# A change to a kernel

A Trainium2 kernel in Tile for eight cores. Each change is traced through the code before it is run; then its result is given, and at the end why.

## The inputs

From the reference program:

~~~python
kernel_name = 'mk_xattn_ffn_d1_seqx_r2_866993'
~~~

The reference program's inputs, by name, type and shape, before any split over the cores:

~~~text
x: bfloat16 [8, 512, 512]
ctx_1024: bfloat16 [8, 77, 512]
L0_xattn_Wq: bfloat16 [512, 512]
L0_xattn_bq: bfloat16 [512]
L0_xattn_Wk: bfloat16 [512, 512]
L0_xattn_bk: bfloat16 [512]
L0_xattn_Wv: bfloat16 [512, 512]
L0_xattn_bv: bfloat16 [512]
L0_ffn_W_qkv: bfloat16 [512, 1536]
L0_ffn_b_qkv: bfloat16 [1536]
L0_ffn_W_gate: bfloat16 [512, 8]
L0_ffn_b_gate: bfloat16 [8]
L0_ffn_W_experts: bfloat16 [8, 512, 512]
L0_ffn_b_experts: bfloat16 [8, 512]
~~~

## The kernel

This version passes the check below.

~~~python
import concourse.bass as bass
from concourse import mybir
from concourse.libnrt import (
    PhysicalAddress,
    get_dma_mask_from_physical,
    logical_to_physical_core_id,
)
from concourse.masks import make_identity
BF = mybir.dt.bfloat16
F32 = mybir.dt.float32
ACT = mybir.ActivationFunctionType
OP = mybir.AluOpType
AX = mybir.AxisListType
ENG = mybir.EngineType
GROUP = [list(range(8))]
CORES = ("core_a", "core_b", "hbm")
D, S, E, H, NE = 512, 512, 77, 16, 8
EPS = 1e-5
def input_shard_spec():
    return {"x": (CORES, None, None), "ctx_1024": (CORES, None, None), "L0_xattn_Wk": (CORES, None)}
BOUND = 60.0
def fallback(tc, nc, psum, wk, att, q2T, k2T, vaug, blk, ident, scale):
    qm = wk.tile([128, 128], BF, name="fqm", bufs=1)
    mx = wk.tile([128, 1], F32, name="fmx", bufs=1)
    pr = wk.tile([128, S], BF, name="fpr", bufs=1)
    pT = wk.tile([128, 4, 128], BF, name="fpT", bufs=1)
    ri = wk.tile([128, 1], F32, name="fri", bufs=1)
    with tc.For_i(0, 4, 1) as qt, tc.For_i(0, 4, 1) as g:
        for j in range(4):
            sc = psum.tile([128, S], F32, name="fsc", tag="sc")
            tp = psum.tile([128, 4, 128], BF, name="ftp", tag="po0")
            po = psum.tile([128, 33], F32, name="fpo", tag="po1")
            nc.vector.tensor_scalar(qm[:], q2T[:, bass.ds(g, 1), bass.ds(qt * 128, 128)].squeeze(1), blk[:, j : j + 1], None, OP.mult)
            nc.tensor.matmul(sc[:], qm[:], k2T[:, bass.ds(g, 1), :].squeeze(1), start=True, stop=True)
            nc.vector.tensor_reduce(mx[:], sc[:], axis=AX.X, op=OP.max)
            nc.vector.tensor_scalar(mx[:], mx[:], -scale, None, OP.mult)
            nc.scalar.activation(pr[:], sc[:], ACT.Exp, bias=mx[:], scale=scale)
            for kt in range(4):
                nc.tensor.transpose(tp[:, kt, :], pr[:, kt * 128 : (kt + 1) * 128], ident[:])
            nc.vector.tensor_copy(pT[:], tp[:])
            for kt in range(4):
                nc.tensor.matmul(
                    po[:], pT[:, kt, :], vaug[:, kt, bass.ds(g * 4 + j, 1), :].squeeze(1), start=(kt == 0), stop=(kt == 3)
                )
            nc.vector.reciprocal(ri[:], po[:, 32:33])
            nc.vector.tensor_scalar(
                att[:, bass.ds(qt, 1), bass.ds(g * 128 + j * 32, 32)].squeeze(1), po[:, 0:32], ri[:], None, OP.mult
            )
def kernel(tc, ins, outs):
    nc = tc.nc
    out = outs[0]
    x_d = ins["x"][0]
    ext_d = ins["ctx_1024"][0]
    def wt(ap):
        return ap.rearrange("(t p) f -> p t f", p=128)
    with (
        tc.sbuf_pool(name="const", bufs=1) as cst,
        tc.sbuf_pool(name="wts", bufs=1) as wp,
        tc.sbuf_pool(name="act", bufs=1) as ap_,
        tc.sbuf_pool(name="work", bufs=2) as wk,
        tc.sbuf_pool(name="es", bufs=3) as esp,
    ):
        x = ap_.tile([128, 4, D], BF, name="x")
        xr = wt(x_d)
        wq = wp.tile([128, 4, D], BF, name="wq")
        wks = wp.tile([64, D], BF, name="wks")
        ext = wp.tile([E, D], BF, name="ext")
        wv = wp.tile([128, 4, D], BF, name="wv")
        wqkv = wp.tile([128, 4, 3 * D], BF, name="wqkv")
        wg = wp.tile([128, 4, NE], BF, name="wg")
        we = wp.tile([128, NE, 4, D], BF, name="we")
        rows = wp.tile([12, 128], BF, name="rows")
        bvb = cst.tile([128, D], BF, name="bvb")
        bv2b = cst.tile([128, D], BF, name="bv2b")
        bgb = cst.tile([128, NE], BF, name="bgb")
        bex = cst.tile([NE, D], BF, name="bex")
        ident = cst.tile([128, 128], BF, name="ident")
        make_identity(nc, ident[:])
        nc.gpsimd.dma_start(out=rows[0:4, :], in_=ins["L0_xattn_bq"][:].rearrange("(a b) -> a b", b=128))
        wq_d = wt(ins["L0_xattn_Wq"][:, :])
        nc.sync.dma_start(out=wks[:], in_=ins["L0_xattn_Wk"][:, :])
        nc.scalar.dma_start(out=wq[:, 0, :], in_=wq_d[:, 0, :])
        for a in range(1, 4):
            nc.sync.dma_start(out=wq[:, a, :], in_=wq_d[:, a, :])
        for t in range(4):
            nc.sync.dma_start(out=x[:, t, :], in_=xr[:, t, :])
        nc.gpsimd.dma_start(out=rows[4:12, :], in_=ins["L0_ffn_b_qkv"][0 : 2 * D].rearrange("(a b) -> a b", b=128))
        nc.sync.dma_start(out=ext[:], in_=ext_d)
        nc.sync.dma_start(out=wv[:], in_=wt(ins["L0_xattn_Wv"][:, :]))
        zt = cst.tile([128, S], BF, name="zt")
        nc.vector.memset(zt[:], 0.0)
        negh = cst.tile([128, 4], F32, name="negh")
        nc.vector.memset(negh[:], -0.5)
        iota8 = cst.tile([128, NE], F32, name="iota8")
        nc.gpsimd.iota(iota8[:], pattern=[[1, NE]], base=0, channel_multiplier=0, allow_small_or_imprecise_dtypes=True)
        blk = cst.tile([128, 4], F32, name="blk")
        nc.gpsimd.memset(blk[:], 1.0)
        nc.gpsimd.affine_select(
            out=blk[:], in_=blk[:], pattern=[[-32, 4]], base=0, channel_multiplier=1, compare_op=OP.is_ge, fill=0.0
        )
        nc.gpsimd.affine_select(
            out=blk[:], in_=blk[:], pattern=[[32, 4]], base=31, channel_multiplier=-1, compare_op=OP.is_ge, fill=0.0
        )
        ones = cst.tile([128, 1], F32, name="ones")
        nc.gpsimd.memset(ones[:], 1.0)
        oneb = cst.tile([128, 1], BF, name="oneb")
        nc.gpsimd.memset(oneb[:], 1.0)
        mine = wp.tile([128, 5, 64], BF, name="mine")
        nc.gpsimd.memset(mine[:, 4, :], 0.0)
        every = wp.tile([128, 5, 8, 64], BF, name="every")
        vaug = ap_.tile([128, 4, H, 33], BF, name="vaug")
        nc.gpsimd.memset(vaug[:, :, :, 32:33], 1.0)
        dmy = cst.tile([128, 1], F32, name="dmy")
        xb = ap_.tile([128, 4, D], BF, name="xb", tag="xb")
        x1 = ap_.tile([128, 4, D], BF, name="x1")
        h = ap_.tile([128, 4, D], BF, name="h", tag="h")
        hT = ap_.tile([128, 4, S], BF, name="hT")
        h2 = ap_.tile([128, 4, D], BF, name="h2")
        h2T = ap_.tile([128, 4, S], BF, name="h2T")
        x1b = ap_.tile([128, 4, D], BF, name="x1b", tag="xb")
        att = ap_.tile([128, 4, D], BF, name="att", tag="vtok")
        q2T = ap_.tile([128, 4, S], BF, name="q2T", tag="qT")
        k2T = ap_.tile([128, 4, S], BF, name="k2T", tag="h")
        hs = ap_.tile([128, NE, 4, S], BF, name="hs", tag="hs")
        cb = ap_.tile([128, NE, S], BF, name="cb")
        cT = wk.tile([NE, 4, 128], BF, name="cT", bufs=1)
        flag = wk.tile([1, 1], mybir.dt.int32, name="flag", bufs=1)
        with tc.manual_schedule(engines={ENG.PE, ENG.Activation, ENG.DVE, ENG.Pool, ENG.SP}):
            with tc.psum_pool(name="psA", bufs=1) as psA:
                def tpt():
                    return psA.tile([128, 4, 128], BF, name="tp", tag="tp", bufs=2)
                def mmt():
                    return psA.tile([128, S], F32, name="mm", tag="mm", bufs=4)
                nc.scalar.activation(dmy[:], zt[:, 0:1], ACT.Exp)
                st = wk.tile([128, 4, 6], F32, name="st", bufs=1)
                mv = wk.tile([128, 4, 2], F32, name="mv", bufs=1)
                sd = wk.tile([128, 4], F32, name="sd", bufs=1)
                rs = wk.tile([128, 4], F32, name="rs", bufs=1)
                extT = wp.tile([128, 4, E], BF, name="extT")
                bT = cst.tile([128, 12], F32, name="bT")
                bqT = cst.tile([128, 4], BF, name="bqT")
                def bn(t):
                    nc.vector.bn_stats(st[:, t, :], x[:, t, :])
                def agg(t):
                    nc.vector.bn_aggr(mv[:, t, :], st[:, t, :])
                def rstd1(q):
                    nc.vector.tensor_scalar(sd[:, q], mv[:, q, 1], EPS, None, OP.add)
                    rstd(q)
                def rstd(q):
                    nc.gpsimd.tensor_tensor(rs[:, q], sd[:, q], negh[:, q], OP.pow)
                xs = wk.tile([128, 4], F32, name="xs", bufs=1)
                sq = wk.tile([128, 4], F32, name="sq", bufs=1)
                def sum3():
                    jk = wk.tile([128, D], BF, name="jk")
                    nc.scalar.activation(jk[:], x[:, 3, :], ACT.Copy, accum_out=xs[:, 3:4])
                def sq3():
                    jk = wk.tile([128, D], BF, name="jk")
                    nc.scalar.activation(
                        jk[:], x[:, 3, :], ACT.Square, bias=xs[:, 3:4], scale=-float(D), accum_out=sq[:, 3:4]
                    )
                def var3():
                    nc.vector.tensor_scalar(sd[:, 2:3], mv[:, 2, 1:2], EPS, None, OP.add)
                    nc.vector.tensor_scalar(mv[:, 3, 0:1], xs[:, 3:4], 1.0 / D, None, OP.mult)
                    nc.vector.tensor_scalar(sd[:, 3:4], sq[:, 3:4], 1.0 / D**3, EPS, OP.mult, OP.add)
                def norm(t):
                    nc.vector.tensor_scalar(
                        h[:, t, :], x[:, t, :], mv[:, t, 0:1], rs[:, t : t + 1], OP.subtract, OP.mult
                    )
                def warm(n, wu=None):
                    if wu is None:
                        wu = mmt()
                    for _ in range(n):
                        nc.tensor.matmul(wu[:], zt[:, :128], zt[:], start=True, stop=True)
                    return wu
                def transp(src, dstT, t, dve=False):
                    tp = tpt()
                    for c in range(4):
                        nc.tensor.transpose(tp[:, c, :], src[:, t, c * 128 : (c + 1) * 128], ident[:])
                    (nc.vector.tensor_copy if dve else nc.scalar.copy)(dstT[:, :, t * 128 : (t + 1) * 128], tp[:])
                warm(5)
                wqT = ap_.tile([128, 4, D], BF, name="wqT", tag="vtok")
                wkT = wp.tile([128, 4, 64], BF, name="wkT")
                vext = wk.tile([E, D], BF, name="vext", bufs=1)
                def wk_tr():
                    tp = tpt()
                    for hh in range(4):
                        nc.tensor.transpose(tp[:, hh, :64], wks[:, hh * 128 : (hh + 1) * 128], ident[:64, :64])
                    nc.scalar.copy(wkT[:], tp[:, :, :64])
                def wq_tr(a, dve=False):
                    tp = psA.tile([128, 4, 128], BF, name="tpm", tag="mm", bufs=4)
                    for hh in range(4):
                        nc.tensor.transpose(tp[:, hh, :], wq[:, a, hh * 128 : (hh + 1) * 128], ident[:])
                    (nc.vector.tensor_copy if dve else nc.scalar.copy)(wqT[:, :, a * 128 : (a + 1) * 128], tp[:])
                def v_tok(t, dve=False):
                    pv = mmt()
                    for a in range(4):
                        nc.tensor.matmul(
                            pv[:], hT[:, a, t * 128 : (t + 1) * 128], wv[:, a, :], start=(a == 0), stop=(a == 3)
                        )
                    (nc.vector.tensor_copy if dve else nc.scalar.copy)(vtok[:, t, :], pv[:])
                wk_tr()
                wq_tr(0)
                wq_tr(1, True)
                tpb = psA.tile([128, 12], BF, name="tpb", tag="ss", bufs=2)
                nc.tensor.transpose(tpb[:, 0:4], rows[0:4, :], ident[:4, :4])
                nc.vector.tensor_copy(bqT[:], tpb[:, 0:4])
                wq_tr(2)
                bn(0)
                agg(0)
                rstd1(slice(0, 1))
                wq_tr(3)
                pb_ = psA.tile([1, 64], F32, name="pb_", tag="ss", bufs=2)
                for hh in range(4):
                    nc.tensor.matmul(pb_[:], bqT[:, hh : hh + 1], wkT[:, hh, :], start=(hh == 0), stop=(hh == 3))
                nc.scalar.copy(mine[0:1, 4, :], pb_[:])
                pm_ = psA.tile([128, 4, 64], F32, name="pm_", tag="ss", bufs=2)
                for a in range(4):
                    for hh in range(4):
                        nc.tensor.matmul(
                            pm_[:, a, :], wqT[:, hh, a * 128 : (a + 1) * 128], wkT[:, hh, :],
                            start=(hh == 0), stop=(hh == 3),
                        )
                nc.scalar.copy(mine[:, 0:4, :], pm_[:])
                vtok = ap_.tile([128, 4, D], BF, name="vtok", tag="vtok")
                with tc.collective(replica_groups=GROUP, shared_outs=[every[:]], sems=1) as cc0:
                    cc0.remote_dma_broadcast_einops(every[:], mine[:], remote_sem=cc0.sems[0], repeat="R p a j -> S p a R j")
                    bn(1)
                    agg(1)
                    rstd1(slice(1, 2))
                    norm(0)
                    warm(3)
                    sum3()
                    transp(h, hT, 0)
                    bn(2)
                    sq3()
                    agg(2)
                    norm(1)
                    tp = tpt()
                    for a in range(4):
                        nc.tensor.transpose(tp[:, a, :E], ext[:, a * 128 : (a + 1) * 128], ident[:E, :E])
                    nc.scalar.copy(extT[:], tp[:, :, :E])
                    v_tok(0)
                    var3()
                    rstd(slice(2, 4))
                    transp(h, hT, 1, dve=True)
                    norm(2)
                    norm(3)
                    tpb2 = psA.tile([128, 12], BF, name="tpb2", tag="ss", bufs=2)
                    nc.tensor.transpose(tpb2[:], rows[:], ident[:12, :12])
                    nc.scalar.copy(bT[:], tpb2[:])
                    pe_ = mmt()
                    for a in range(4):
                        nc.tensor.matmul(pe_[:E, :], extT[:, a, :], wv[:, a, :], start=(a == 0), stop=(a == 3))
                    nc.scalar.copy(vext[:], pe_[:E, :])
                    cc0.wait_inc(cc0.sems[0], 16, acquire=[every[:]])
                pbt = psA.tile([128, 4], F32, name="pbt", tag="ss", bufs=2)
                for c in range(4):
                    nc.tensor.matmul(
                        pbt[:, c : c + 1], every[0:1, 4, 2 * c : 2 * c + 2, :].rearrange("p r j -> p (r j)"), oneb[0:1, :], start=True, stop=True
                    )
                bpT = wk.tile([128, 4], F32, name="bpT", bufs=1)
                nc.vector.tensor_copy(bpT[:], pbt[:])
                fence = nc.dram_tensor("fence", [128, 4], F32)
                nc.sync.dma_start(out=fence[:, :], in_=bpT[:])
                nc.sync.dma_start(out=bvb[:], in_=ins["L0_xattn_bv"][:].partition_broadcast(128))
                wqkv_d = wt(ins["L0_ffn_W_qkv"][:, :])
                for j in (2, 1, 0):
                    nc.sync.dma_start(out=wqkv[:, :, j * D : (j + 1) * D], in_=wqkv_d[:, :, j * D : (j + 1) * D])
                nc.sync.dma_start(out=wg[:], in_=wt(ins["L0_ffn_W_gate"][:, :]))
                nc.sync.dma_start(out=bgb[:], in_=ins["L0_ffn_b_gate"][:].partition_broadcast(128))
                nc.sync.dma_start(out=bv2b[:], in_=ins["L0_ffn_b_qkv"][2 * D : 3 * D].partition_broadcast(128))
                nc.sync.dma_start(out=bex[:], in_=ins["L0_ffn_b_experts"][:, :])
                for e in range(NE):
                    nc.sync.dma_start(out=we[:, e], in_=wt(ins["L0_ffn_W_experts"][e]))
                pT = ap_.tile([128, 4, S], BF, name="pT", tag="qT")
                prod = ap_.tile([128, 4, S], BF, name="prod", tag="hs")
                def p_mm(c, i):
                    q = slice(256 * i, 256 * i + 256)
                    pp = mmt()
                    for a in range(4):
                        nc.tensor.matmul(
                            pp[:, :256], every[:, a, 2 * c : 2 * c + 2, :].rearrange("p r j -> p (r j)"), hT[:, a, q],
                            start=(a == 0), stop=(a == 3),
                        )
                    if (c, i) == (3, 1):
                        nc.vector.tensor_scalar(pT[:, c, q], pp[:, :256], bpT[:, c : c + 1], None, OP.add)
                    else:
                        nc.scalar.activation(pT[:, c, q], pp[:, :256], ACT.Identity, bias=bpT[:, c : c + 1])
                    nc.vector.tensor_tensor(prod[:, c, q], pT[:, c, q], hT[:, c, q], OP.mult)
                nm = wk.tile([128, 4], F32, name="nm", bufs=1)
                ee = wk.tile([128, 4, E + 1], BF, name="ee", bufs=1)
                ssum = wk.tile([128, 4], F32, name="ssum", bufs=1)
                rr = wk.tile([128, 4], F32, name="rr", bufs=1)
                dg = wk.tile([128, 4, 128], BF, name="dg", bufs=1)
                eT = wk.tile([E, 4, 128], BF, name="eT", bufs=1)
                def s_mm(i):
                    ps = psA.tile([128, 2, E + 1], F32, name="ps_s", tag="ss", bufs=2)
                    for u in range(2):
                        q = slice((2 * i + u) * 128, (2 * i + u + 1) * 128)
                        for c in range(4):
                            nc.tensor.matmul(ps[:, u, :E], pT[:, c, q], extT[:, c, :], start=(c == 0), stop=(c == 3))
                    for u in range(2):
                        q = slice((2 * i + u) * 128, (2 * i + u + 1) * 128)
                        for c in range(4):
                            nc.tensor.matmul(
                                ps[:, u, E : E + 1], prod[:, c, q], oneb[:], start=(c == 0), stop=(c == 3)
                            )
                    nc.vector.tensor_reduce(nm[:, 2 * i : 2 * i + 2], ps[:], axis=AX.X, op=OP.max, negate=True)
                    return ps
                def exps(i, ps):
                    for u in range(2):
                        t = 2 * i + u
                        nc.scalar.activation(
                            ee[:, t, :], ps[:, u, :], ACT.Exp, bias=nm[:, t : t + 1], accum_out=ssum[:, t : t + 1]
                        )
                def e_tr(i, eng):
                    tp = tpt()
                    for t in (2 * i, 2 * i + 1):
                        nc.tensor.transpose(tp[:E, t % 2, :], ee[:, t, :E], ident[:])
                    nc.vector.tensor_copy(eT[:, 2 * i : 2 * i + 2, :], tp[:E, 0:2, :])
                    for t in (2 * i, 2 * i + 1):
                        eng.tensor_scalar(dg[:, t, :], ident[:], ee[:, t, E : E + 1], None, OP.mult)
                    nc.vector.reciprocal(rr[:, 2 * i : 2 * i + 2], ssum[:, 2 * i : 2 * i + 2])
                for t in range(4):
                    nc.gpsimd.tensor_tensor(xb[:, t, :], x[:, t, :], bvb[:], OP.add)
                p_mm(0, 0)
                transp(h, hT, 2)
                transp(h, hT, 3, dve=True)
                for c in range(1, 4):
                    p_mm(c, 0)
                p_mm(0, 1)
                p_mm(1, 1)
                ps0 = s_mm(0)
                p_mm(2, 1)
                exps(0, ps0)
                p_mm(3, 1)
                v_tok(1)
                e_tr(0, nc.vector)
                ps1 = s_mm(1)
                exps(1, ps1)
                lg = wk.tile([128, 4, NE], F32, name="lg", bufs=1)
                def x1_mm(t, px=None):
                    if px is None:
                        px = mmt()
                    nc.tensor.matmul(px[:], dg[:, t, :], vtok[:, t, :], start=True, stop=False)
                    nc.tensor.matmul(px[:], eT[:, t, :], vext[:], start=False, stop=True)
                    return px
                def x1_ev(t, px):
                    nc.vector.scalar_tensor_tensor(
                        x1[:, t, :], px[:], rr[:, t : t + 1], xb[:, t, :], OP.mult, OP.add,
                        accum_out=xs[:, t : t + 1],
                    )
                def x1_stat(t):
                    jk = wk.tile([128, D], BF, name="jk")
                    nc.scalar.activation(
                        jk[:], x1[:, t, :], ACT.Square, bias=xs[:, t : t + 1], scale=-float(D), accum_out=sq[:, t : t + 1]
                    )
                def x1_var(i):
                    q = slice(2 * i, 2 * i + 2)
                    nc.vector.tensor_scalar(sd[:, q], sq[:, q], 1.0 / D**3, EPS, OP.mult, OP.add)
                    rstd(q)
                    nc.vector.tensor_scalar(xs[:, q], xs[:, q], -1.0 / D, None, OP.mult)
                def x1_norm(t):
                    nc.vector.tensor_scalar(
                        h2[:, t, :], x1[:, t, :], xs[:, t : t + 1], rs[:, t : t + 1], OP.add, OP.mult
                    )
                def x1_bn(t):
                    nc.vector.bn_stats(st[:, t, :], x1[:, t, :])
                def x1_bn_norm(t):
                    nc.vector.tensor_scalar(
                        h2[:, t, :], x1[:, t, :], mv[:, t, 0:1], rs[:, t : t + 1], OP.subtract, OP.mult
                    )
                def gate_mm(i):
                    pg = psA.tile([128, 2, NE], F32, name="pg", tag="ss", bufs=2)
                    for t in (2 * i, 2 * i + 1):
                        for a in range(4):
                            nc.tensor.matmul(
                                pg[:, t % 2, :], h2T[:, a, t * 128 : (t + 1) * 128], wg[:, a, :],
                                start=(a == 0), stop=(a == 3),
                            )
                    return pg
                def gate_ev(i, pg):
                    nc.vector.tensor_tensor(
                        lg[:, 2 * i : 2 * i + 2, :], pg[:], bgb[:].unsqueeze(1).to_broadcast([128, 2, NE]), OP.add
                    )
                def v_ops(pool, t, eng):
                    cell = {}
                    def mm(a):
                        if a == 0:
                            cell["pv"] = pool.tile(
                                [128, D], F32, name="pv2", tag="mm" if pool is psA else "pm", bufs=4 if pool is psA else 2
                            )
                        nc.tensor.matmul(
                            cell["pv"][:], h2T[:, a, t * 128 : (t + 1) * 128], wqkv[:, a, 2 * D :],
                            start=(a == 0), stop=(a == 3),
                        )
                        if a == 3:
                            src = cell["pv"][:].rearrange("p (h d) -> p h d", d=32)
                            if eng is nc.scalar:
                                eng.copy(vaug[:, t, :, 0:32], src)
                            else:
                                eng.tensor_copy(vaug[:, t, :, 0:32], src)
                    return [(lambda a=a: mm(a)) for a in range(4)]
                mq = wk.tile([128, 2, 4], F32, name="mq", bufs=1)
                def qk_ops(pool, c, j, lo=0, hi=S):
                    cell = {}
                    def mm(a):
                        if a == 0:
                            cell["pq"] = pool.tile(
                                [128, S], F32, name="pq2", tag="mm" if pool is psA else "pm", bufs=4 if pool is psA else 2
                            )
                        pq = cell["pq"]
                        nc.tensor.matmul(
                            pq[:, lo:hi], wqkv[:, a, j * D + c * 128 : j * D + (c + 1) * 128], h2T[:, a, lo:hi],
                            start=(a == 0), stop=(a == 3),
                        )
                        if a == 3 and pool is not psA:
                            qk_ev(c, j, pq, lo, hi)
                    return cell, [(lambda a=a: mm(a)) for a in range(4)]
                def qk_ev_act(c, j, pq, lo, hi):
                    nc.scalar.activation(
                        (q2T, k2T)[j][:, c, lo:hi], pq[:, lo:hi], ACT.Identity, bias=bT[:, 4 + 4 * j + c : 5 + 4 * j + c]
                    )
                def qk_ev(c, j, pq, lo, hi):
                    nc.vector.tensor_scalar(
                        (q2T, k2T)[j][:, c, lo:hi], pq[:, lo:hi], bT[:, 4 + 4 * j + c : 5 + 4 * j + c], None, OP.add
                    )
                def qk_abs(c, j):
                    nc.vector.tensor_reduce(
                        mq[:, j, c : c + 1], (q2T, k2T)[j][:, c, :], axis=AX.X, op=OP.max, apply_absolute_value=True
                    )
                px = [x1_mm(0), x1_mm(1)]
                x1_ev(0, px[0])
                x1_stat(0)
                x1_ev(1, px[1])
                x1_stat(1)
                v_tok(2, dve=True)
                e_tr(1, nc.gpsimd)
                v_tok(3)
                px += [x1_mm(2), x1_mm(3)]
                x1_var(0)
                x1_norm(0)
                x1_norm(1)
                x1_ev(2, px[2])
                x1_ev(3, px[3])
                transp(h2, h2T, 0)
                x1_stat(2)
                x1_stat(3)
                transp(h2, h2T, 1, dve=True)
                x1_var(1)
                for f in v_ops(psA, 0, nc.vector):
                    f()
                for j in (1, 0):
                    cell, fs = qk_ops(psA, 0, j, 0, 256)
                    for f in fs:
                        f()
                    qk_ev_act(0, j, cell["pq"], 0, 256)
                x1_norm(2)
                x1_norm(3)
                vf = v_ops(psA, 1, nc.vector)
                for f in vf[:2]:
                    f()
                transp(h2, h2T, 2)
                transp(h2, h2T, 3, dve=True)
                vf[2]()
                vf[3]()
                cell, fs = qk_ops(psA, 0, 0, 256, 512)
                for f in fs:
                    f()
                qk_ev_act(0, 0, cell["pq"], 256, 512)
                pg0 = gate_mm(0)
                pg1 = gate_mm(1)
                gate_ev(0, pg0)
                gate_ev(1, pg1)
                for t in range(4):
                    nc.gpsimd.tensor_tensor(x1b[:, t, :], x1[:, t, :], bv2b[:], OP.add)
            m8 = wk.tile([128, 4, NE], F32, name="m8", bufs=1)
            i8 = wk.tile([128, 4, NE], mybir.dt.uint32, name="i8", bufs=1)
            i8f = wk.tile([128, 4, 2], F32, name="i8f", bufs=1)
            ge = wk.tile([128, 4, NE], F32, name="ge", bufs=1)
            gs = wk.tile([128, 4], F32, name="gs", bufs=1)
            k0 = wk.tile([128, 4, NE], F32, name="k0", bufs=1)
            k1 = wk.tile([128, 4, NE], F32, name="k1", bufs=1)
            comb = wk.tile([128, 4, NE], BF, name="comb", bufs=1)
            def gate_top():
                for t in range(4):
                    nc.vector.max(m8[:, t, :], lg[:, t, :])
                nc.vector.tensor_tensor(ge[:], lg[:], m8[:, :, 0:1].to_broadcast([128, 4, NE]), OP.subtract)
                for t in range(4):
                    nc.vector.max_index(i8[:, t, :], m8[:, t, :], lg[:, t, :])
                nc.vector.tensor_copy(i8f[:], i8[:, :, 0:2])
                iob = iota8[:].unsqueeze(1).to_broadcast([128, 4, NE])
                nc.vector.tensor_tensor(k0[:], iob, i8f[:, :, 0:1].to_broadcast([128, 4, NE]), OP.is_equal)
                nc.vector.tensor_tensor(k1[:], iob, i8f[:, :, 1:2].to_broadcast([128, 4, NE]), OP.is_equal)
                nc.vector.tensor_tensor(k0[:], k0[:], k1[:], OP.add)
            def gate_exp():
                nc.scalar.activation(ge[:], ge[:], ACT.Exp)
            def gate_comb():
                nc.vector.tensor_reduce(gs[:], ge[:], axis=AX.X, op=OP.add)
                nc.vector.reciprocal(gs[:], gs[:])
                nc.vector.tensor_tensor(k0[:], k0[:], ge[:], OP.mult)
                nc.vector.tensor_tensor(comb[:], k0[:], gs[:].unsqueeze(2).to_broadcast([128, 4, NE]), OP.mult)
            def gate_rest(pool):
                tp = pool.tile([128, 4, 128], BF, name="ctp", tag="pm", bufs=2)
                for t in range(4):
                    nc.tensor.transpose(tp[:NE, t, :], comb[:, t, :], ident[:])
                nc.vector.tensor_copy(cT[:], tp[:NE])
                cdram = nc.dram_tensor("cdram", [NE, S], BF)
                nc.sync.dma_start(out=cdram[:, :], in_=cT[:].rearrange("e t s -> e (t s)"))
                for lo, hi in ((0, 2), (2, NE)):
                    nc.sync.dma_start(
                        out=cb[:, lo:hi, :],
                        in_=cdram[lo:hi, :].rearrange("e s -> (e s)").partition_broadcast(128).rearrange(
                            "p (e s) -> p e s", s=S
                        ),
                    )
            def hs_ev(e):
                nc.vector.tensor_tensor(hs[:, e], h2T[:], cb[:, e, :].unsqueeze(1).to_broadcast([128, 4, S]), OP.mult)
            recv = [ap_.tile([128, 8, D], BF, name=f"recv{t}") for t in range(4)]
            stage = [ap_.tile([128, D], BF, name=f"stage{t}") for t in range(4)]
            scale = 1.0 / (32.0**0.5)
            with tc.psum_pool(name="psB", bufs=1, reuse_waits="tile") as psB:
                state = {"pm": {}}
                def moe_pm(t):
                    if t not in state["pm"]:
                        state["pm"][t] = psB.tile([128, D], F32, name="pm", tag="pm", bufs=2)
                    return state["pm"][t]
                def moe_ops(t, lo=0, hi=D):
                    def bias():
                        nc.tensor.matmul(moe_pm(t)[:, lo:hi], cT[:, t, :], bex[:, lo:hi], start=True, stop=False)
                    def mm(e, a):
                        nc.tensor.matmul(
                            moe_pm(t)[:, lo:hi], hs[:, e, a, t * 128 : (t + 1) * 128], we[:, e, a, lo:hi],
                            start=False, stop=(e == NE - 1 and a == 3),
                        )
                    return [bias] + [(lambda e=e, a=a: mm(e, a)) for e in range(NE) for a in range(4)]
                fill = qk_ops(psB, 0, 1, 256, 512)[1] + v_ops(psB, 2, nc.vector) + v_ops(psB, 3, nc.vector)
                for c in range(1, 4):
                    for j in (1, 0):
                        fill += qk_ops(psB, c, j)[1]
                def moe_ev(t):
                    nc.vector.tensor_tensor(stage[t][:], moe_pm(t)[:], x1b[:, t, :], OP.add)
                mark = []
                for t in range(2):
                    fill += moe_ops(t) + [lambda t=t: moe_ev(t)]
                    mark.append(len(fill))
                fill += moe_ops(2)
                done = [0]
                def filler(n):
                    for f in fill[done[0] : done[0] + n]:
                        f()
                    done[0] = min(len(fill), done[0] + n)
                def guard(pb_ap):
                    mp = wk.tile([128, 4], F32, name="mp", bufs=1)
                    mp4 = wk.tile([128, 4, 4], F32, name="mp4", bufs=1)
                    nc.vector.tensor_tensor(mp[:], mq[:, 0, :], mq[:, 1, :], OP.mult)
                    nc.vector.tensor_tensor(
                        mp4[:], mp[:].unsqueeze(2).to_broadcast([128, 4, 4]),
                        blk[:].unsqueeze(1).to_broadcast([128, 4, 4]), OP.mult,
                    )
                    pb = pb_ap
                    nc.tensor.matmul(
                        pb, ones[:], mp4[:].rearrange("p a b -> p (a b)"), start=False, stop=True, skip_group_check=True
                    )
                    fl = wk.tile([1, 1], F32, name="fl", bufs=1)
                    nc.vector.tensor_reduce(fl[:], pb, axis=AX.X, op=OP.max)
                    nc.vector.tensor_scalar(flag[:], fl[:], BOUND / scale, None, OP.is_le)
                po = None
                units = [(g, kt) for g in range(4) for kt in range(4)]
                pend = None
                HS = {3: (0,), 4: (1,), 5: (2,), 6: (3,), 7: (4,), 8: (5, 6), 9: (7,)}
                ABS = {10: 0, 11: 1, 12: 2, 13: 3}
                FILL = [8, 7, 6, 6, 6, 6] + [6] * 10
                def av(g, kt, es, po, j0, j1):
                    for j in range(j0, j1):
                        for qt in range(4):
                            nc.tensor.matmul(
                                po[qt // 2][:, qt % 2, j, :], es[:, j, qt * 128 : (qt + 1) * 128],
                                vaug[:, kt, 4 * g + j, :],
                                start=(kt == 0 and j == 0 and qt % 2 == 0), stop=(kt == 3), skip_group_check=True,
                            )
                def po_ev(g, po):
                    for i in range(2):
                        ri = wk.tile([128, 2, 4], F32, name="ri")
                        nc.vector.reciprocal(ri[:], po[i][:, :, :, 32])
                        nc.vector.tensor_tensor(
                            att[:, 2 * i : 2 * i + 2, g * 128 : (g + 1) * 128].rearrange("p u (j d) -> p u j d", d=32),
                            po[i][:, :, :, 0:32], ri[:].unsqueeze(3).to_broadcast([128, 2, 4, 32]), OP.mult,
                        )
                for r, (g, kt) in enumerate(units):
                    sc = psB.tile([128, 4, S], F32, name="sc", tag="sc")
                    es = esp.tile([128, 4, S], BF, name="es")
                    for j in range(4):
                        nc.tensor.matmul(
                            sc[:, j, :], k2T[32 * j : 32 * j + 32, g, kt * 128 : (kt + 1) * 128],
                            q2T[32 * j : 32 * j + 32, g, :], start=True, stop=True,
                        )
                    for u in range(2):
                        nc.scalar.activation(
                            es[:, 2 * u : 2 * u + 2, :], sc[:, 2 * u : 2 * u + 2, :], ACT.Exp, scale=scale
                        )
                        if r == 0 and u == 0:
                            gate_top()
                            gate_exp()
                            gate_comb()
                    if pend:
                        av(*pend, 2, 4)
                        if pend[1] == 3:
                            po_ev(pend[0], pend[3])
                    if kt == 0:
                        pot = [psB.tile([128, 280], F32, name=f"po{i}", tag=f"po{i}") for i in range(2)]
                        po = [p[:, :264].rearrange("p (u j d) -> p u j d", u=2, j=4) for p in pot]
                    filler(FILL[r])
                    if r == 0:
                        gate_rest(psB)
                    for e in HS.get(r, ()):
                        hs_ev(e)
                    if r in ABS:
                        qk_abs(ABS[r], 0)
                        qk_abs(ABS[r], 1)
                    if r == 14:
                        guard(pot[1][0:1, 264:280])
                    av(g, kt, es, po, 0, 2)
                    pend = (g, kt, es, po)
                av(*pend, 2, 4)
                po_ev(pend[0], pend[3])
                with tc.collective(replica_groups=GROUP, shared_outs=[r[:] for r in recv], sems=6) as cc:
                    def send(i, t, lo, hi):
                        if t < 2:
                            nc.vector.tensor_tensor(stage[t][:], stage[t][:], att[:, t, :], OP.add)
                        else:
                            nc.vector.tensor_tensor(stage[t][:, lo:hi], moe_pm(t)[:, lo:hi], x1b[:, t, lo:hi], OP.add)
                        rows_t = out[:, t * 128 : (t + 1) * 128, lo:hi].rearrange("r p d -> p r d")
                        for arm in tc.SwitchCoreId([ENG.Pool, ENG.SP], n=256):
                            me = arm.logical % 8
                            dst = logical_to_physical_core_id(arm.logical - me, arm.node_id_4, trn_type="TRN2")
                            if me:
                                pa = PhysicalAddress.from_phys(dst, node_id=arm.node_id_4)
                                cc.remote_dma(
                                    recv[t][:, me, lo:hi], stage[t][:, lo:hi], remote_sem=cc.sems[i], pid=pa.pnc,
                                    routing_id=pa.rid, dma_engine_mask=get_dma_mask_from_physical(arm.pa.phys, dst),
                                )
                            else:
                                cc.wait_entry_barrier(synchronizes=[recv[t][:, :, lo:hi]])
                                n = sum(
                                    get_dma_mask_from_physical(
                                        logical_to_physical_core_id(arm.logical + r, arm.node_id_4, trn_type="TRN2"), dst
                                    ).bit_count()
                                    for r in range(1, 8)
                                )
                                nc.sync.dma_start(out=rows_t[:, 0, :], in_=stage[t][:, lo:hi])
                                cc.wait_inc(cc.sems[i], n, acquire=[recv[t][:, :, lo:hi]])
                                nc.sync.dma_start(out=rows_t[:, 1:, :], in_=recv[t][:, 1:, lo:hi])
                    safe = nc.values_load(
                        flag[:], min_val=0, max_val=1,
                        skip_runtime_bounds_check_because="the flag is the result of a comparison",
                    )
                    with tc.If(safe < 1):
                        fallback(tc, nc, psB, wk, att, q2T, k2T, vaug, blk, ident, scale)
                    for t in (2, 3):
                        nc.gpsimd.tensor_tensor(x1b[:, t, :], att[:, t, :], x1b[:, t, :], OP.add)
                    for t in range(4):
                        if t < 2:
                            filler(max(0, mark[t] - done[0]))
                            send(t, t, 0, D)
                        elif t == 2:
                            filler(len(fill))
                            send(2, 2, 0, D)
                        else:
                            for k, (lo, hi) in enumerate(((0, 256), (256, 384), (384, 512))):
                                state["pm"].pop(3, None)
                                for f in moe_ops(3, lo, hi):
                                    f()
                                send(3 + k, 3, lo, hi)
~~~

## The check

Each version is built for the chip and then run in the instruction-level simulator with its race detector on. The run must end, and the outputs must be finite and agree with the reference within bounds. A version can fail by a data race, a semaphore race, a deadlock, NaN or inf, wrong values, a read of memory that it has not written, or a refusal by the build. The simulator fills memory that was never written with NaN and refuses most reads of bytes that still belong to an earlier tile. Tile gives a tile its slot at its first write; tiles of one tag take their slots in the order in which the code first writes them, while other ready work may be reordered; a deadlock over slots is found when the kernel is built.

## Change 1, to the kernel above

~~~diff
--- before.py
+++ after.py
@@ -568,9 +568,9 @@
                 po = None
                 units = [(g, kt) for g in range(4) for kt in range(4)]
                 pend = None
-                HS = {3: (0,), 4: (1,), 5: (2,), 6: (3,), 7: (4,), 8: (5, 6), 9: (7,)}
+                HS = {4: (1,), 5: (2,), 6: (3,), 7: (4,), 8: (5, 6), 9: (7,)}
                 ABS = {10: 0, 11: 1, 12: 2, 13: 3}
-                FILL = [8, 7, 6, 6, 6, 6] + [6] * 10
+                FILL = [8, 7, 7, 6, 6, 6] + [6] * 10
                 def av(g, kt, es, po, j0, j1):
                     for j in range(j0, j1):
                         for qt in range(4):
@@ -610,9 +610,11 @@
                     if kt == 0:
                         pot = [psB.tile([128, 280], F32, name=f"po{i}", tag=f"po{i}") for i in range(2)]
                         po = [p[:, :264].rearrange("p (u j d) -> p u j d", u=2, j=4) for p in pot]
+                    if r == 1:
+                        gate_rest(psB)
+                    if r == 3:
+                        hs_ev(0)
                     filler(FILL[r])
-                    if r == 0:
-                        gate_rest(psB)
                     for e in HS.get(r, ()):
                         hs_ev(e)
                     if r in ABS:
~~~

### Trace

1. The hunks, in order.
 - `HS` loses `3: (0,)`. This touches `hs[:, 0]`, `h2T` and `cb[:, 0]`.
 - `FILL[2]` goes from 6 to 7, which shifts every later slice of `fill` by one. This touches tag `pm` and `hs`/`we` index pairs.
 - `gate_rest(psB)` moves from after the filler at r=0 to before the filler at r=1 (tag `pm`, `cT`, `cdram`, `cb`).
 - `hs_ev(0)` moves before the filler at r=3.

2. `gate_rest` at r=1: does it land inside an open `pm` group? `FILL[0]` is 8. The first eight entries are `qk_ops(psB, 0, 1, 256, 512)[1]` (0–3) and `v_ops(psB, 2, ...)` (4–7), both complete with their evacuations. `ctp` therefore takes a `pm` slot between finished groups, as before. `comb` was written at r=0 by `gate_comb()`. The move is closed by the position 8 being a group boundary.

3. Are `cT` and `cb` ready for their readers? The `bias` closure reads `cT` at entry 36, far beyond r=1. `hs_ev(0)` at r=3 comes after both `dma_start(out=cb[:, lo:hi, :])` in the code. VectorE waits for a DMA whose input `cT` was copied earlier on VectorE, so no cycle forms. This closes.

4. Is `hs_ev(0)` before the r=3 filler safe? It is the first write of `hs`, which shares tag `hs` with `prod`. The readers of `prod` are the matmuls in `s_mm`, all issued before psB opens. `hs[:, 0]` is written whole before any `mm(0, a)`. This closes.

5. Does the longer `FILL` keep every filler entry behind its producer? The list is built as follows:
 - entries 0–3 K of c=0, 4–7 V of t=2, 8–11 V of t=3;
 - three values of c times two of j times four, entries 12–35;
 - `moe_ops(0)`: bias at 36, then `mm(e, a)` at 37 + 4e + a, through 68; `moe_ev(0)` at 69.

 Passing code, value of `done` after r=0..8: 8, 15, 21, 27, 33, 39, 45, 51, 57.
 Changed code: 8, 15, 22, 28, 34, 40, 46, 52, 58.

6. First trips into the MoE: r=5 runs 34–39, which is two Q matmuls, the bias and `mm(0, 0..2)`. `hs_ev(0)` ran at r=3. r=6 runs 40–45: `mm(0,3)`, `mm(1,0..3)`, `mm(2,0)`. `hs_ev(1)` ran at r=4 and `hs_ev(2)` at r=5. r=7 runs 46–51: the rest of e=2 and `mm(3,0..2)`; `hs_ev(3)` ran at r=6. All are covered.

7. r=8 runs 52–57. Entry 52 is `mm(3,3)`; 53–56 are `mm(4,0..3)`, covered by `hs_ev(4)` at r=7. Entry 57 is 37 + 20, so it is `mm(5, 0)`. It reads `hs[:, 5, 0, 0:128]` as its stationary operand.
 The writer is `8: (5, 6)` in `HS`, executed by `for e in HS.get(r, ()): hs_ev(e)`, which stands after `filler(FILL[r])`. The read therefore precedes the only write of that slice in the code. In the passing version r=8 ran 51–56 and ended exactly at `mm(4,3)`, so the margin was zero and the added entry consumes it.

8. Could Tile order the write first? Dependencies come from the code's access order, so the later `hs_ev(5)` is a write after a read and must wait for that matmul. No reordering rescues it, and the pair is ordered, so it is not a race.

9. What do those bytes hold? Each `hs[:, e]` is 4 × 512 × 2 = 4096 bytes per partition, so e=5 starts at 20480. The earlier `prod` in the same slot is 4 × 512 × 2 = 4096 bytes and covers only e=0. Bytes at 20480 were written by nothing. The simulator holds NaN there, and the matmul would carry it into `pm` and then `stage[0]`.

10. Remaining slices: r=9 runs 58–63, `mm(5,1..3)` and `mm(6,0..2)`, both after `hs_ev(5)` and `hs_ev(6)`. r=10 runs 64–69, with `mm(7, a)` at 65–68 after `hs_ev(7)` at r=9. `qk_abs(1)` and later read Q/K finished by entry 35 at r=5. The unit r=4 needs g=1, entries 12–19, done by r=2. No further fault appears.

11. The decisive fault is certain on every schedule: TensorE reads `hs[:, 5, 0, :]` before its first write. The forecast is a read of never-written memory; NaN in the output is the same fault seen downstream and ranks second.

Verdict before the run: it reads memory that it has not written, or goes out of bounds (chance of passing: 3 in 100).

### Result

The version read memory that it had not written, or went out of bounds.

~~~text
concourse.bass_interp.WorkerFailure: Worker process crashed during simulation: 1 (exit code 1), 2 (exit code 1), 3 (exit code 1), 4 (exit code 1), 5 (exit code 1), 6 (exit code 1), 7 (exit code 1), 8 (exit code 1)
Worker 1 raised RuntimeError: Attempt to read data for sbuf tensor hs_170 (id: 40) accessed memory that's uninitialized
(The other workers' errors are in this exception's `raised`, and on stderr.)
~~~

## Trying a fix

Step 7 found it: the uninitialized read of sbuf tensor hs_170 is mm(5, 0), entry 57, which FILL[2] = 7 pulls ahead of hs_ev(5) in r=8. The repair must write hs[:, 5] before that filler; scheduling it at r=7 keeps the longer FILL.

~~~diff
--- before.py
+++ after.py
@@ -569,5 +569,5 @@
                 units = [(g, kt) for g in range(4) for kt in range(4)]
                 pend = None
-                HS = {4: (1,), 5: (2,), 6: (3,), 7: (4,), 8: (5, 6), 9: (7,)}
+                HS = {4: (1,), 5: (2,), 6: (3,), 7: (4, 5), 8: (6,), 9: (7,)}
                 ABS = {10: 0, 11: 1, 12: 2, 13: 3}
                 FILL = [8, 7, 7, 6, 6, 6] + [6] * 10
~~~

With hs_ev(5) at the end of r=7, entry 57 at r=8 reads written bytes. Expert 6 is written at r=8 and first read at r=9; expert 7 is written at r=9 and first read at r=10. No tile or byte is added, and cb[:, 5] was requested at r=1. The remaining risk is a fault of the moved gate_rest or hs_ev(0) that the crash hid; steps 2 to 4 hold, so it weighs little. Chance of passing: 93 in 100.

The patched version passed the check.

The run confirms that the kernel passes with `hs_ev(5)` issued at r=7; the patched version was not run on a chip. The patch cures the fault, because the operand is now written before its read. It keeps every other line of the change and gives up only the later place of `hs_ev(5)` in VectorE's code order. Another place to mend is `FILL`: 5 instead of 6 at r=8 would leave entry 57 to r=9.

## Why change 1 failed

Code order decides the case: a filler entry may read only what was issued before it, and the loop over `HS.get(r, ())` stands after `filler(FILL[r])`, so a slice written in one unit serves the next unit's filler at the earliest. `8: (5, 6)` also stands in the kernel that passes, where `FILL[2]` of 6 ended r=8 at entry 56.

A chip would be harmed too, since by the code's own order the matmul would add a product of leftover bytes to the sum over all experts that `pm` holds for t=0 (not run).

The trace in hindsight. The forecast was right, and step 7 decided it. The offset in step 9 holds, and the refused read agrees with its claim that nothing had written those bytes. The end of step 9 does not hold: the simulator refused the read as uninitialized, so no NaN was carried into `pm` or `stage[0]`. The patched version's pass supports steps 2 to 4, because it keeps the moved `gate_rest` and `hs_ev(0)`. It also supports step 10, which found no second fault.

To carry over. When a change alters the length of one slice of a filler schedule, recompute which entries each later trip runs and check that every operand's writer is issued before the instruction that reads it, especially where the old slice ended exactly on a boundary.
